# A change to a kernel

A Trainium2 kernel in Tile. Each change is traced through the code before it is run; then its result is given, and at the end why.

## The inputs

From the reference program:

~~~python
kernel_name = 'mk_gnn_resnorm_d4_gnn_r32_69cb88'
~~~

The reference program's inputs, by name, type and shape:

~~~text
x: float32 [3125, 128]
src: int32 [103125]
dst: int32 [103125]
edge_weight: float32 [103125]
L0_gnn_weight: float32 [128, 128]
L0_gnn_b: float32 [128]
L1_gnn_W: float32 [128, 128]
L1_gnn_att_src: float32 [4, 32]
L1_gnn_att_dst: float32 [4, 32]
L1_gnn_gat_bias: float32 [128]
L1_gnn_skip_W: float32 [128, 128]
L1_gnn_skip_b: float32 [128]
L1_gnn_ln_g: float32 [128]
L1_gnn_ln_b: float32 [128]
L2_gnn_Wq: float32 [128, 128]
L2_gnn_Wk: float32 [128, 128]
L2_gnn_Wv: float32 [128, 128]
L2_gnn_Wo: float32 [128, 128]
L3_gnn_w1_l: float32 [128, 256]
L3_gnn_w1_r: float32 [128, 256]
L3_gnn_b1: float32 [256]
L3_gnn_w2_l: float32 [256, 128]
L3_gnn_w2_r: float32 [256, 128]
L3_gnn_b2: float32 [128]
~~~

## The kernel

This version passes the check below. Parts that the changes do not touch are left out, as marked.

~~~python
from contextlib import ExitStack
import concourse.bass as bass
from concourse import mybir
from concourse.masks import make_identity
from concourse._compat import with_exitstack
F32 = mybir.dt.float32
BF16 = mybir.dt.bfloat16
F16 = mybir.dt.float16
F32R = mybir.dt.float32r
I32 = mybir.dt.int32
AF = mybir.ActivationFunctionType
OP = mybir.AluOpType
AX = mybir.AxisListType
PSUM = bass.MemoryType.PSUM
P = 128
N = 3125
NB = 25
NP = NB * P
NF = N // P
NR = N - NF * P
E = 103125
# ... lines 22 to 28 left out
H, C = 4, 32
# ... lines 30 to 34 left out
):
    nc = tc.nc
    cst = ctx.enter_context(tc.tile_pool(name="cst", bufs=1))
# ... lines 38 to 41 left out
    ident = cst.tile([P, P], F32, name="ident")
# ... lines 43 to 55 left out
    def after_all(d, those):
        for e in those:
            info = mybir.DependencyInfo(mybir.DependencyClass.Sync, mybir.DependencyReason.DATA)
            tc.add_manual_dep(d.ins, e.ins.name, info, reason="additions to the table")
    with ExitStack() as st:
        ep = st.enter_context(tc.tile_pool(name="ep", bufs=1))
# ... lines 62 to 70 left out
        rest = E - full
# ... lines 72 to 102 left out
        g_row = row("g_row", l1_g, P)
        b_row = row("b_row", l1_b, P)
# ... lines 105 to 159 left out
    def copy(o, i):
        evac[0] ^= 1
        if evac[0]:
            nc.scalar.copy(o, i)
        else:
            nc.vector.tensor_copy(o, i)
    def transposed(ps, o, i):
        for b0, n in GB:
# ... lines 168 to 172 left out
        for b0, n in GB:
# ... lines 174 to 181 left out
        for b0, n in GB:
# ... lines 183 to 191 left out
    def layer_norm(o, i):
        with tc.tile_pool(name="ln", bufs=1) as lp:
            bs = lp.tile([P, NB, 6], F32, name="bs")
            mv = lp.tile([P, NB, 2], F32, name="mv")
# ... lines 196 to 199 left out
            sd = lp.tile([P, NB], F32, name="sd")
# ... lines 201 to 205 left out
    with ExitStack() as st:
        fp = st.enter_context(tc.tile_pool(name="fp0", bufs=1))
        cp = st.enter_context(tc.tile_pool(name="cp0", bufs=2))
        ps = st.enter_context(tc.tile_pool(name="ps0", bufs=1, space=PSUM))
        ap = st.enter_context(tc.tile_pool(name="ap0", bufs=1, space=PSUM))
        xT = fp.tile([P, NP], F32, name="xT")
# ... lines 212 to 228 left out
    with ExitStack() as st:
        lp = st.enter_context(tc.tile_pool(name="lp1", bufs=1))
        asr = lp.tile([P, H, NP], F32, name="asr")
        adc = lp.tile([P, NB, H], F32, name="adc")
        with tc.tile_pool(name="fp1", bufs=1) as fp, tc.tile_pool(name="ps1", bufs=4, space=PSUM) as ps:
            xT = fp.tile([P, NP], F32, name="xT")
# ... lines 235 to 250 left out
        cp = st.enter_context(tc.tile_pool(name="cp1", bufs=2))
        sp = st.enter_context(tc.tile_pool(name="sp1", bufs=3))
        ps = st.enter_context(tc.tile_pool(name="ps1b", bufs=4, space=PSUM))
# ... lines 254 to 320 left out
    with ExitStack() as st:
        lp = st.enter_context(tc.tile_pool(name="lp2", bufs=1))
        qT = lp.tile([P, NP], F32, name="qT")
        kT = lp.tile([P, NP], F32, name="kT")
        with tc.tile_pool(name="fp2", bufs=1) as fp, tc.tile_pool(name="ps2", bufs=4, space=PSUM) as ps:
            xT = fp.tile([P, NP], F32, name="xT")
# ... lines 327 to 332 left out
        cp = st.enter_context(tc.tile_pool(name="cp2", bufs=2))
        sp = st.enter_context(tc.tile_pool(name="sp2", bufs=3))
        ps = st.enter_context(tc.tile_pool(name="ps2b", bufs=3, space=PSUM))
        ss = st.enter_context(tc.tile_pool(name="ss2", bufs=3, space=PSUM))
        ap = st.enter_context(tc.tile_pool(name="ap2", bufs=2, space=PSUM))
        for i in range(NB):
# ... lines 339 to 357 left out
            nc.vector.reciprocal(z, z)
            acc = ap.tile([P, 512], F32, name="acc")
            ct = cp.tile([P, NB, P], F32, name="ct")
            for b0, n in GB:
                tr = ps.tile([P, 512], F32, name="tr")
                for k in range(n):
                    nc.tensor.transpose(tr[:, k * P : (k + 1) * P], cc[:, (b0 + k) * P : (b0 + k + 1) * P], ident)
                copy(ct[:, b0 : b0 + n, :].rearrange("p b d -> p (b d)"), tr[:, : n * P])
            nc.sync.dma_start(ctd[:, :, i * P : (i + 1) * P].rearrange("b p d -> p b d"), ct)
            for b0, n in GB:
                tr = ps.tile([P, 512], F32, name="tr")
                for k in range(n):
                    nc.tensor.transpose(tr[:, k * P : (k + 1) * P], t[:, (b0 + k) * P : (b0 + k + 1) * P], ident)
                eT = sp.tile([P, 512], F32, name="eT")
# ... lines 372 to 378 left out
    with ExitStack() as st:
        fp = st.enter_context(tc.tile_pool(name="fp3", bufs=1))
        cp = st.enter_context(tc.tile_pool(name="cp3", bufs=3))
        ps = st.enter_context(tc.tile_pool(name="ps3", bufs=1, space=PSUM))
        ap = st.enter_context(tc.tile_pool(name="ap3", bufs=1, space=PSUM))
        rdeg = fp.tile([P, NB], F32, name="rdeg")
        nc.vector.tensor_scalar(rdeg, deg, 1.0, None, OP.max)
        nc.vector.reciprocal(rdeg, rdeg)
        rdr = fp.tile([P, NP], F32, name="rdr")
        for b0, n in GB:
            t = ps.tile([P, 512], F32, name="tr")
            for k in range(n):
                nc.tensor.transpose(t[:, k * P : (k + 1) * P], rdeg[:, b0 + k : b0 + k + 1].to_broadcast([P, P]), ident)
            copy(rdr[:, b0 * P : (b0 + n) * P], t[:, : n * P])
        def mean(o, i):
            acc = ap.tile([P, len(CH), 512], F32, name="acc")
            for b in range(NB):
                ct = cp.tile([P, NP], F32, name="ct")
                nc.sync.dma_start(ct, ctd[b])
                for k, (c, n) in enumerate(CH):
                    nc.tensor.matmul(acc[:, k, :n], i[:, b, :], ct[:, c : c + n], start=(b == 0), stop=(b == NB - 1))
            for k, (c, n) in enumerate(CH):
                nc.vector.tensor_tensor(o[:, c : c + n], acc[:, k, :n], rdr[:, c : c + n], OP.mult)
        xT = fp.tile([P, NP], F32, name="xT")
        transposed(ps, xT, x)
        aT = fp.tile([P, NP], F32, name="aT")
        mean(aT, x)
        uT = fp.tile([P, 2, NP], F32, name="uT")
        for f in range(2):
            for c, n in CH:
                t = ps.tile([P, 512], F32, name="tr")
                nc.tensor.matmul(t[:, :n], w1l[:, f * P : (f + 1) * P], aT[:, c : c + n], start=True, stop=False)
                nc.tensor.matmul(t[:, :n], w1r[:, f * P : (f + 1) * P], xT[:, c : c + n], start=False, stop=True)
                nc.scalar.activation(uT[:, f, c : c + n], t[:, :n], AF.Relu, bias=b1[:, f : f + 1])
        for b0, n in GB:
# ... lines 414 to 421 left out
        vT = fp.tile([P, NP], F32, name="vT")
# ... lines 423 to 434 left out
ER = 816
# ... lines 436 to 453 left out
QG = [(0, 12), (12, 13)]
GN = 13
LN = N - (NB - 1) * P
GT = [(0, 4), (4, 4), (8, 4), (12, 4), (16, 4), (20, 2), (22, 2), (24, 1)]
NE = N + 1
CN = [(c, min(512, NE - c)) for c in range(0, NE, 512)]
# ... lines 460 to 465 left out
):
    nc = tc.nc
    cst = ctx.enter_context(tc.tile_pool(name="f_cst", bufs=1))
# ... lines 469 to 472 left out
    ident = cst.tile([P, P], F32, name="f_ident")
    make_identity(nc, ident)
    ident_b = cst.tile([P, P], BF16, name="ident_b")
    nc.vector.tensor_copy(ident_b, ident)
    ones = cst.tile([P, P], F32, name="ones")
    nc.vector.memset(ones, 1.0)
# ... lines 479 to 484 left out
    def copy(o, i):
        rr[0] ^= 1
        if rr[0]:
            nc.scalar.copy(o, i)
        else:
            nc.vector.tensor_copy(o, i)
    def load(name, ap, shape):
        t = cst.tile(shape, F32, name=name)
        with tc.issue_after(x_load.ins):
# ... lines 494 to 499 left out
    def split3(pool, o, i, shape, name, room=None):
        nc.scalar.copy(o(0), i)
        t = pool.tile(room or shape, F32, name=name + "1")[:, 0 : shape[1]]
        nc.vector.tensor_tensor(t, i, o(0), OP.subtract)
        nc.scalar.copy(o(1), t)
        nc.vector.tensor_tensor(t, t, o(1), OP.subtract)
# ... lines 506 to 508 left out
    zero = ctx.enter_context(ExitStack())
    zps = zero.enter_context(tc.tile_pool(name="f_zps", bufs=1, space=PSUM))
    front = ctx.enter_context(ExitStack())
    kp = front.enter_context(tc.tile_pool(name="kp", bufs=2))
    op_ = front.enter_context(tc.tile_pool(name="f_oh", bufs=2))
    of_ = front.enter_context(tc.tile_pool(name="f_of", bufs=4))
    ep = front.enter_context(tc.tile_pool(name="f_ep", bufs=1))
    three = ctx.enter_context(ExitStack())
# ... lines 517 to 521 left out
    with ExitStack() as st:
# ... lines 523 to 527 left out
        rest = E - full * ER
        for t, v, pad, eng in ((dst_i, dst, 8000, nc.sync), (src_i, src, 0, nc.scalar), (w_f, ew, 0, nc.sync)):
# ... lines 530 to 533 left out
            eng.dma_start(t[full : full + 1, 0:rest], v[full * ER : E].rearrange("(p k) -> p k", p=1))
# ... lines 535 to 548 left out
        nc.vector.tensor_copy(diff[:, 0:1], ident[:, 0:1])
        nc.vector.tensor_tensor(diff[:, 1:], ident[:, 1:], ident[:, 0 : P - 1], OP.subtract)
# ... lines 551 to 577 left out
        nc.vector.tensor_tensor(less, wr[:, :, 0:RR], thr[:, :, None].to_broadcast([P, NG, RR]), OP.is_lt)
        cnt = ea.tile([P, NG], F32, name="cnt")
        nc.vector.tensor_reduce(cnt, less, AX.X, OP.add)
        nc.vector.tensor_tensor(cnt, cnt, wr[:, :, RR], OP.add)
        nc.vector.tensor_scalar(cnt, cnt, 1.0, 0.0, OP.subtract, OP.max)
# ... lines 583 to 585 left out
    for g in range(NG):
# ... lines 587 to 591 left out
        egs.append(eg)
    nc.gpsimd.memset(x[:, NF, :], 0.0)
    with tc.issue_after(td_store.ins):
        x_load = nc.sync.dma_start(x[:, 0:NF, :], x_in[0 : NF * P, :].rearrange("(b p) d -> p b d", p=P))
    nc.sync.dma_start(x[0:NR, NF, :], x_in[NF * P : N, :])
    def columns_of(g):
        eg = egs[g]
        kic = ep.tile([P, EW], F32, name="kic")
        nc.vector.tensor_scalar(
            kic.rearrange("p (a k) -> p a k", k=16), eg[:, :, 0, :], thr[:, g : g + 1], None, OP.subtract
# ... lines 602 to 608 left out
    def keys_of(kid, kic, wei):
# ... lines 610 to 615 left out
        for h in range(2):
            nc.tensor.transpose(t[:, h, :], kid[:, h * P : (h + 1) * P], ident)
            nc.tensor.transpose(t[:, 2 + h, :], kic[:, h * P : (h + 1) * P], ident)
        nc.scalar.copy(k_, t)
        t = cps.tile([P, 4, P], F32, name="t", tag="cw")
        for h in range(2):
            nc.tensor.transpose(t[:, h, :], wei[:, h * P : (h + 1) * P], ident)
        nc.scalar.activation(w_, t[:, 0:2, :], AF.Copy, scale=WS)
        def each(i, h):
            return i[:, h, :].rearrange("p (b w) -> p b w", w=BW)
        def pairs(i, h):
            return each(i, h)[:, :, :, None].to_broadcast([P, P // BW, BW, 2])
# ... lines 628 to 632 left out
        for h in range(2):
            nc.vector.tensor_tensor(each(wt, h), each(w_, h), w2[0][:, :, h, :, 0], OP.subtract)
# ... lines 635 to 637 left out
    def in_two(w_):
# ... lines 639 to 641 left out
        nc.gpsimd.tensor_scalar(u, u, WS, None, OP.subtract)
        nc.gpsimd.tensor_tensor(u, u, w_, OP.subtract)
# ... lines 644 to 657 left out
    g_row = row("f_g_row", l1_g, P)
    b_row = row("f_b_row", l1_b, P)
    att = cst.tile([P, 2 * H], F32, name="f_att")
    nc.gpsimd.memset(att, 0.0)
    for s, a in enumerate((l1_as, l1_ad)):
        for h in range(H):
            with tc.issue_after(x_load.ins):
# ... lines 665 to 680 left out
    for i in range(NL * WN, NP, 10):
        with tc.issue_after(x_load.ins):
            nc.sync.dma_start(wd[i : i + 10, :].rearrange("i k -> (i k)").rearrange("(p k) -> p k", p=P), none)
    def products_of_weights():
        nc.gpsimd.tensor_tensor(both, gb_row, sb_row, OP.add)
        tw = {}
        for name, w in (("l1", l1_wt), ("q", wqt), ("k", wkt), ("v", wvt)):
            t = zps.tile([P, P], F32, name="trw", tag="acc3")
            nc.tensor.transpose(t, w, ident)
# ... lines 690 to 700 left out
    def xw_of(b0, n):
        t = zps.tile([P, 512], F32, name="trx", tag="acc0")
        for k in range(n):
            nc.tensor.transpose(t[:, k * P : (k + 1) * P], x[:, b0 + k, :], ident)
        xT = ep.tile([P, 512], F32, name="f_xTb")
        nc.scalar.copy(xT[:, : n * P], t[:, : n * P])
        t = zps.tile([P, 512], F32, name="trx", tag="acc2")
        for k in range(n):
            nc.tensor.matmul(t[:, k * P : (k + 1) * P], xT[:, k * P : (k + 1) * P], l0_wt, start=True, stop=True)
# ... lines 710 to 712 left out
    def layer_norm(lp, o, i, blocks, scalar=False):
        b0, n = blocks
        bs = lp.tile([P, n, 6], F32, name="bs")
        mv = lp.tile([P, n, 2], F32, name="mv")
        for b in range(n):
            nc.vector.bn_stats(bs[:, b, :], i[:, b0 + b, :])
        for b in range(n):
            nc.vector.bn_aggr(mv[:, b, :], bs[:, b, :])
        sd = lp.tile([P, n], F32, name="sd")
        nc.vector.tensor_scalar(sd, mv[:, :, 1], EPS, None, OP.add)
        nc.scalar.activation(sd, sd, AF.Sqrt)
        nc.vector.reciprocal(sd, sd)
        if scalar:
            ms = lp.tile([P, n], F32, name="ms")
            nc.vector.scalar_tensor_tensor(ms, mv[:, :, 0], -1.0, sd, OP.mult, OP.mult)
            for b in range(n):
                nc.scalar.activation(
                    o[:, b0 + b, :], i[:, b0 + b, :], AF.Identity, bias=ms[:, b : b + 1], scale=sd[:, b : b + 1]
                )
            return
        for b in range(n):
            nc.vector.tensor_scalar(o[:, b0 + b, :], i[:, b0 + b, :], mv[:, b, 0:1], sd[:, b : b + 1], OP.subtract, OP.mult)
    def bias0(acc, n):
        for j in range(n):
            nc.tensor.matmul(acc[:, j, :], ones, l0_br, start=(j == 0), stop=False, skip_group_check=True)
    def adds0(pool, i, accs, blocks):
        b0, n = blocks
        steps = []
        for h in range(0, n, 10):
# ... lines 742 to 746 left out
            for j in range(h, h + m):
                steps.append(lambda j=j, a=cw[:, j - h, :]: nc.tensor.matmul(
# ... lines 749 to 751 left out
        return steps
# ... lines 753 to 762 left out
    sp = front.enter_context(tc.tile_pool(name="f_stg", bufs=2))
    SB = 2
    wv_ = wd.rearrange("(w i) (c d) -> w (i c) d", i=WN, d=P)
    def make(b):
# ... lines 767 to 773 left out
        def twos(k):
            k = k[:, b % 8, :, :, :].rearrange("p q w t -> p (q w) t")
            return k[:, :, None, :].to_broadcast([P, 2 * BW, P // 2, 2])
# ... lines 777 to 782 left out
        for o, k in ((ohd, kd2), (ohc, kc2)):
            for ww in some(0):
                nc.vector.tensor_tensor(
                    packed(o, ww), twos(k)[:, ww],
                    ramp.rearrange("p (a t) -> p a t", t=2)[:, None, :, :].to_broadcast(
# ... lines 788 to 792 left out
        for s in range(2):
# ... lines 794 to 796 left out
            wod.append(f)
# ... lines 798 to 810 left out
    with tc.issue_after(tip[0].ins), tc.issue_after(tip["keys"].ins):
# ... lines 812 to 814 left out
    for b in range(NBT):
# ... lines 816 to 818 left out
        if b % SB == 0:
            cs = sp.tile([P, NB, SB * BW * WN], BF16, name="cs")
            if b + SB == NBT:
                nc.gpsimd.memset(cs[:, :, ((SB - 1) * BW + LW) * WN :], 0.0)
        ws = sp.tile([P, BW, P], F32, name="ws")
        for k in range(0, nw, 4):
# ... lines 825 to 833 left out
            for j in range(4):
                for q in range(2):
                    w = q * BW + k + j
                    for s in range(2):
                        made = nc.tensor.matmul(
# ... lines 839 to 857 left out
        if b == NBT - 1:
            for i in range(0, ZA, 2):
                two = of_.tile([P, 2 * 8, P], F32, name="wod")
                for j in range(2):
                    nc.sync.dma_start(
                        two[:, j * 8 : j * 8 + NB - Z0, :].rearrange("p c d -> p (c d)"),
                        wd[(i + j) * P : (i + j + 1) * P, Z0 * P : NB * P],
                    )
                    extra.append((i + j, two[:, j * 8 : j * 8 + NB - Z0, :]))
# ... lines 867 to 874 left out
        if b == 2:
            with tc.issue_after(made.ins):
# ... lines 877 to 880 left out
            order = ExitStack()
# ... lines 882 to 890 left out
    for a, (b0, n) in zip(acc1, left):
# ... lines 892 to 900 left out
    i0 = (NBT - SB) * BW * WN
# ... lines 902 to 906 left out
    def turned(ps, xT, b0, n, tag="tr"):
        t = ps.tile([P, 512], F32, name="tr", tag=tag)
        for k in range(n):
            nc.tensor.transpose(t[:, k * P : (k + 1) * P], x[:, b0 + k, :], ident)
        copy(xT[:, b0 * P : (b0 + n) * P], t[:, : n * P])
    lp = ctx.enter_context(tc.tile_pool(name="f_p12", bufs=1))
    xT = lp.tile([P, NP], F32, name="f_xT")
    self_ = lp.tile([P, NB, H, C + 1], F32, name="self_")
    vo = self_.rearrange("p b h c -> p b (h c)")
    nq = lp.tile([P, NB], F32, name="nq")
# ... lines 917 to 922 stand in the diff
        due.append((now[0] + k, f))
    def step():
        todo = [f for k, f in due if k <= now[0]]
        due[:] = [(k, f) for k, f in due if k > now[0]]
        for f in todo:
            f()
        now[0] += 1
    def bank():
        return spare[-1]()
    def highest(sp, v, n):
        t = bank()
        nc.tensor.transpose(t[0:n, 0:P], v, ident)
        m = sp.tile([P, 1], F32, name="m_all")
        nc.vector.memset(m, 0.0)
        nc.vector.tensor_reduce(m[0:n, :], t[0:n, 0:P], AX.X, OP.max)
        d = sp.tile([P, 2 * H], F32, name="d_all")[:, 0:n]
        nc.vector.tensor_scalar(d, ident[:, 0:n], m[:, 0:1], None, OP.mult)
        return d
    def spread(d, n, o):
# ... lines 942 to 948 stand in the diff
            nc.vector.bn_stats(bs[:, b, :], i[:, i0 + b, :])
        for b in range(n):
# ... lines 951 to 961 stand in the diff
            nc.scalar.activation(
                o[:, i0 + b, :], i[:, i0 + b, :], AF.Identity, bias=ms[:, b : b + 1], scale=sd[:, b : b + 1]
            )
    def turn4(junk, b0, n):
        def one():
# ... lines 967 to 973 stand in the diff
            for k in range(m):
                b = b0 + k0 + k
                nc.tensor.matmul(t[:, 2 * k * P : 2 * (k + 1) * P], xT[:, b * P : (b + 1) * P], wyv, start=True, stop=True)
            def out_():
                for k in range(m):
                    b = b0 + k0 + k
                    nc.scalar.activation(
                        junk.tile([P, P], BF16, name="junk2"), t[:, 2 * k * P : (2 * k + 1) * P], AF.Square,
                        accum_out=nq[:, b : b + 1],
                    )
                nc.vector.tensor_copy(
# ... lines 985 to 1035 stand in the diff
        sa = l1.tile([P, NB, 2 * H], F32, name="sa")
        nas = l1.tile([P, NB, H], F32, name="nas")
        bas = l1.tile([P, NB, H], F32, name="bas")
        fa = l1.tile([P, 2, NB, H], F32, name="fa")
        fb = l1.tile([P, 2, NB, H], F32, name="fb")
        own1 = l1.tile([P, NB, H], F32, name="own1")
        km = l1.tile([P, H], F32, name="km")
        add_ = dram.tile([H, NP], F32, name="add_")
        nc.gpsimd.memset(vp[:, :, :, 0, V1 - 1 : V1], 1.0)
# ... lines 1045 to 1048 left out
        fp = st.enter_context(tc.tile_pool(name="f_fp1", bufs=2))
        cp = st.enter_context(tc.tile_pool(name="f_cp1", bufs=6))
        mp = st.enter_context(tc.tile_pool(name="f_mp1", bufs=6))
        dp = st.enter_context(tc.tile_pool(name="f_dp1", bufs=2))
        tail = ExitStack()
# ... lines 1054 to 1056 left out
        def scores1(g):
            b0, n = GB[g]
            tag = f"acc{min(g, 2) if b0 < Z0 else 1}"
            turned(zps, xT, b0, n, tag)
            t, a = (t8, b0) if b0 < Z0 else (zps.tile([P, 512], F32, name="tr_s", tag="acc0"), 0)
            for k in range(n):
                nc.tensor.matmul(
                    t[:, (a + k) * 2 * H : (a + k + 1) * 2 * H], xT[:, (b0 + k) * P : (b0 + k + 1) * P], watt,
# ... lines 1065 to 1069 left out
            nc.tensor.matmul(t[0:H, : n * P], watt[:, H:], xT[:, b0 * P : (b0 + n) * P], start=True, stop=True)
            ad = fp.tile([H, 512], F32, name="ad", bufs=1)
# ... lines 1072 to 1078 left out
        def factors(b0, n):
            b = slice(b0, b0 + n)
            kb = km[:, None, :].to_broadcast([P, n, H])
            ta = fp.tile([P, NB, H], F32, name="ta", bufs=1)[:, 0:n]
            nc.vector.tensor_tensor(ta, sa[:, b, 0:H], kb, OP.subtract)
            u = fp.tile([P, NB, H], F32, name="u", bufs=1)[:, 0:n]
            nc.vector.tensor_tensor(u, sa[:, b, H:], kb, OP.add)
            e = fp.tile([P, 2, NB, H], F32, name="e", bufs=1)[:, :, 0:n]
# ... lines 1087 to 1096 left out
        def values(b):
            n = min(2, NB - b)
            t = zps.tile([P, 2, P], F32, name="trw2", tag=f"acc{b // 2 % 2}")
            for k in range(n):
                nc.tensor.matmul(t[:, k, :], xT[:, (b + k) * P : (b + k + 1) * P], l1_wt, start=True, stop=True)
            h_ = t[:, 0:n].rearrange("p b (h c) -> p b h c", c=C)
            v = fp.tile([P, 2, H, 2 * F1], F32, name="v")[:, 0:n]
            for s in range(2):
                nc.vector.tensor_tensor(
                    v[:, :, :, s * F1 : s * F1 + C], h_, fa[:, s, b : b + n, :, None].to_broadcast([P, n, H, C]), OP.mult
                )
                nc.gpsimd.tensor_copy(v[:, :, :, s * F1 + C], fa[:, s, b : b + n])
            nc.gpsimd.tensor_tensor(
                self_[:, b : b + n, :, 0:C], v[:, :, :, 0:C], own1[:, b : b + n, :, None].to_broadcast([P, n, H, C]),
                OP.mult,
            )
            split3(fp, lambda s: vp[:, b : b + n, :, s, 0 : 2 * F1], v, [P, n, H, 2 * F1], "vs", [P, 2, H, 2 * F1])
            for k in range(n):
                nc.vector.tensor_scalar(
                    vp[:, b + k, :, :, 2 * F1 : 3 * F1], vp[:, b + k, :, :, F1 : 2 * F1], -1.0, None, OP.mult
                )
# ... lines 1118 to 1123 stand in the diff
                adr = dp.tile([P, GN * P], F32, name="adr")
                nc.sync.dma_start(
                    adr[:, : n * P],
                    bass.AP(tensor=add_.tensor, offset=add_.offset + h * NP + i0 * P, ap=[[0, P], [1, n * P]]),
                )
                adrs[g, h] = adr
            ct = cp.tile([P, GN * P], BF16, name="ct1")
# ... lines 1131 to 1144 stand in the diff
        keep = {}
        def top():
            heads(t8, 0, Z0)
            ex = fp.tile([P, H], F32, name="ex", bufs=1)
            nc.vector.tensor_reduce(ex, sa[:, 0:Z0, 0:H].rearrange("p b h -> p h b"), AX.X, OP.max)
            keep["d"] = highest(fp, ex, H)
        marks[7] = top
        marks[9] = lambda: (spread(keep["d"], H, km), factors(0, Z0))
        ready = 0
        for i in range(NB):
# ... lines 1155 to 1158 left out
            if i in (19, 21, 23):
                masks(*items[(i - 19) // 2])
            if i >= 13 and i % 2:
                values(ready)
                ready += 2
        tail.close()
        sp = st.enter_context(tc.tile_pool(name="f_sp1", bufs=2))
        later(3, lambda: scores1(Z0 // 4))
        later(5, lambda: scores1(Z0 // 4 + 1))
        later(7, lambda: factors(Z0, NB - Z0))
        for g, (b0, n) in enumerate(left):
            end0(acc1[g], b0, n)
        def in_range():
# ... lines 1172 to 1188 stand in the diff
                return acc[k // 2][:, k % 2 * HW : (k % 2 + 1) * HW].rearrange("p (s c) -> p s c", s=3)[:, :, a:z]
            nc.tensor.matmul(
# ... lines 1191 to 1197 stand in the diff
        def skips(b, last):
            n = min(4, last - b)
            t = bank()
            for k in range(n):
# ... lines 1202 to 1213 stand in the diff
            pool = lp if last else sp
            nz = pool.tile([P, GN, PW], F32, name="nz")[:, 0:n]
            for k in range(0, n, 2):
                m = min(2, n - k)
                nc.vector.tensor_reduce(
                    nz[:, k : k + m], acc[k // 2][:, 0 : m * HW].rearrange("p (b s c) -> p b c s", s=3, c=PW), AX.X, OP.add
                )
            hi = nz[:, :, 0:F1]
            lo = nz[:, :, F1 : 2 * F1]
            fbb = [fb[:, s, i0 : i0 + n, h, None].to_broadcast([P, n, F1]) for s in range(2)]
# ... lines 1224 to 1226 left out
            nc.gpsimd.tensor_tensor(hi, hi, self_[:, i0 : i0 + n, h, :], OP.add)
            if h == 0:
                nc.gpsimd.tensor_copy(deg[:, i0 : i0 + n], nz[:, :, 2 * F1])
            def quotients():
                rz = pool.tile([P, GN], F32, name="rz")[:, 0:n]
                nc.vector.tensor_scalar(rz, hi[:, :, C], 1e-38, None, OP.max)
                nc.vector.reciprocal(rz, rz)
                nc.gpsimd.tensor_tensor(
                    hi[:, :, 0:C], hi[:, :, 0:C], rz[:, :, None].to_broadcast([P, n, C]), OP.mult
# ... lines 1236 to 1252 stand in the diff
            if (g, h, c) == (1, 0, 0):
                zero.close()
                ap = st.enter_context(tc.tile_pool(name="f_ap1", bufs=1, space=PSUM))
                spare.append(lambda: ap.tile([P, 512], F32, name="few"))
            if c == 0:
                if g == 0:
                    acc = [zps.tile([P, 512], F32, name="acc1", tag=f"acc{k}") for k in (3, 4, 2)]
# ... lines 1260 to 1290 stand in the diff
    cb3 = ctx.enter_context(tc.tile_pool(name="f_cb3", bufs=4))
    ips = {}
    def in_parts(g, i):
        n = GB[g][1]
        o = p3.tile([P, n, 2, P], F32R, name=f"ip{g}")
        nc.scalar.copy(o[:, :, 0, :], i)
        nc.vector.tensor_tensor(o[:, :, 1, :], i, o[:, :, 0, :], OP.subtract)
        return o
    turns3 = [0]
    early = {}
    def loaded(i):
        t = cb3.tile([P, CW], BF16, name="ct3", bufs=5)
        w = 1
        for d in i.shape[1:]:
            w *= d
        o = t[:, 0:w]
        if len(i.shape) == 3:
            o = o.rearrange("p (b n) -> p b n", b=i.shape[1])
        nc.sync.dma_start(o, i)
        return t, w
    def widened(t, w, on_v=2):
        o = cb3.tile([P, CW], F32R, name="cr3")
        turns3[0] += 1
        if turns3[0] % on_v == 0:
# ... lines 1315 to 1321 left out
    with ExitStack() as st:
        l2 = st.enter_context(tc.tile_pool(name="f_lp2", bufs=1))
        yT = l2.tile([P, NP], F32, name="yT")
        cp = st.enter_context(tc.tile_pool(name="f_cp2", bufs=3))
        ss = st.enter_context(tc.tile_pool(name="f_ss2", bufs=3, space=PSUM))
        ap = st.enter_context(tc.tile_pool(name="f_ap2", bufs=1, space=PSUM))
        spare.append(lambda: ss.tile([P, 512], F32, name="s"))
        ends.append(l2)
        def turned_y(a, n):
            t = bank()
            nc.tensor.matmul(t[:, :n], wyv[:, 0:P], xT[:, a : a + n], start=True, stop=True)
            copy(yT[:, a : a + n], t[:, :n])
        def degrees():
            nc.vector.tensor_scalar(rdeg, deg, 1.0, None, OP.max)
            nc.vector.reciprocal(rdeg, rdeg)
            rd_ = dram.tile([NB, P], F32, name="rd_")
            t = bank()
            nc.tensor.transpose(t[0:NB, 0:P], rdeg, ident)
# ... lines 1340 to 1343 left out
        items = [(q, c) for q in range(len(QG)) for c in range(NB)]
        es = {}
        split = QG[1][0] * P
        def scores(q, c):
            i0, n = QG[q]
            w = min(n * P, N - i0 * P)
            ct = cp.tile([P, 13 * P], BF16, name="ct2")
            nc.sync.dma_start(ct[:, :w], ctd[c, :, i0 * P : i0 * P + w])
# ... lines 1352 to 1354 left out
            for a, m in SN[q]:
                s = ss.tile([P, 512], F32, name="s")
                nc.tensor.matmul(
                    s[:, :m], xT[:, c * P : (c + 1) * P], yT[:, i0 * P + a : i0 * P + a + m], start=True, stop=True
                )
                nc.scalar.activation(e[:, a : a + m], s[:, :m], AF.Exp, bias=nm[:, q : q + 1], scale=scale)
                nc.vector.tensor_tensor(e[:, a : a + m], e[:, a : a + m], ct[:, a : a + m], OP.mult)
            es[q, c] = e
        def products2(acc, q, c, k):
            nc.tensor.matmul(
                acc[k // 3][:, (k % 3) * (P + 1) : (k % 3 + 1) * (P + 1)], es[q, c][:, k * P : (k + 1) * P],
                vo[:, c, 0 : P + 1], start=(c == 0 and k % 3 == 0),
                stop=(c == NB - 1 and (k % 3 == 2 or k == QG[q][1] - 1)), skip_group_check=True,
            )
        def finish2(q):
            i0, n = QG[q]
            halves = [(i0, n // 2), (i0 + n // 2, n - n // 2)]
            keep = {}
            def one(h):
                keep[h] = norm1(ends[-1], r, *halves[h])
                later(1, lambda: two(h))
            def two(h):
                norm2(keep[h], x, r, *halves[h])
                if h == 0:
                    later(1, lambda: one(1))
                elif q == 0:
                    for g in range(3):
                        later(1 + g, lambda g=g: ips.update({g: in_parts(g, x[:, 4 * g : 4 * g + 4, :])}))
            if q == 0:
                later(1, lambda: one(0))
# ... lines 1385 to 1388 left out
        scores(*items[0])
        acc = None
        for x_, (q, c) in enumerate(items):
# ... lines 1392 to 1394 left out
            step()
# ... lines 1396 to 1407 left out
            if x_ + 1 < len(items):
                scores(*items[x_ + 1])
# ... lines 1410 to 1412 left out
            elif c == NB - 1:
# ... lines 1414 to 1418 left out
                for k0 in range(0, n, 3):
# ... lines 1420 to 1423 left out
                    nc.vector.reciprocal(z[:, 0:m], z[:, 0:m])
# ... lines 1425 to 1432 left out
    HB = 3
    HC = 3
    with ExitStack() as st:
        fp = st.enter_context(tc.tile_pool(name="f_fp3", bufs=1))
        lp = st.enter_context(tc.tile_pool(name="f_lp3", bufs=2))
        ps = st.enter_context(tc.tile_pool(name="f_ps3", bufs=1, space=PSUM))
        ap = st.enter_context(tc.tile_pool(name="f_ap3", bufs=1, space=PSUM))
        aT = fp.tile([P, NP], F32, name="f_aT")
        uT = fp.tile([P, 2, NP], F32, name="f_uT")
# ... lines 1442 to 1446 left out
        def add1(ct, b, k):
            for s in range(2):
                done = nc.tensor.matmul(
                    acc[k][:, : CN[k][1]], ips[b // 4][:, b % 4, s, :], ct, start=(b == 0 and s == 0),
# ... lines 1451 to 1453 left out
        for b in range(NB - HB):
            for h in range(2):
                ct = early[b, h] if b < 2 else widened(*loaded(half3(b, h)))
                for k in ((0, 1, 2), (3, 4, 5, 6))[h]:
                    a = CN[k][0] - h * CN[3][0]
                    done = add1(ct[:, a : a + CN[k][1]], b, k)
            if 3 <= b < 17 and b % 2:
                with tc.issue_after(done.ins):
                    turned(ps, xT, *GB[(b - 3) // 2])
            if b == 18:
                sd = fp.tile([P, 2], F32, name="f_sumdeg")
                nc.vector.tensor_reduce(sd[:, 0:1], deg, AX.X, OP.add)
                nc.vector.tensor_reduce(sd[:, 1:2], whole.rearrange("p h k -> p (h k)"), AX.X, OP.add)
                t = ps.tile([P, 512], F32, name="tr")
                nc.tensor.matmul(t[:, 0:2], ones, sd, start=True, stop=True)
# ... lines 1469 to 1475 left out
        def hidden(k):
            c, n = CN[k]
            for f in range(2):
                t = ap.tile([P, 512], F32, name=f"acc3_{k}") if f == 0 else ps.tile([P, 512], F32, name="tr")
                nc.tensor.matmul(t[:, :n], w1l[:, f * P : (f + 1) * P], aT[:, c : c + n], start=True, stop=False)
                nc.tensor.matmul(t[:, :n], w1r[:, f * P : (f + 1) * P], xT[:, c : c + n], start=False, stop=True)
# ... lines 1482 to 1500 left out
        for k in range(K + 3):
            if k < K:
                c, n = CN[k]
                ct = widened(*loaded(ctd[NB - HB : NB, :, c : c + n].rearrange("b p n -> p b n")))
                for b in range(HB):
                    add1(ct[:, b * n : (b + 1) * n], NB - HB + b, k)
# ... lines 1507 to 1513 left out
        mv = fp.tile([P, NB, 2], F32, name="mv3")
        sg = {}
        by = {}
        def add2(acc, ct, b):
            for p in range(2):
                nc.tensor.matmul(
                    acc, ups[b // 4][:, b % 4, p, :], ct, start=(b == 0 and p == 0), stop=(b == NB - 1 and p == 1)
# ... lines 1521 to 1527 left out
        def turned_back(c, n):
# ... lines 1529 to 1531 left out
            for j in range(m):
                w = min(P, n - j * P)
                nc.tensor.transpose(t[0:w, j, :], sg[c][:, j * P : j * P + w], ident)
# ... lines 1535 to 1539 left out
        def moments(b, n):
# ... lines 1541 to 1543 left out
            ] + [lambda j=j: nc.vector.bn_aggr(mv[:, b + j, :], bs[:, j, :]) for j in range(n)]
        def some(name, n, d=F32):
            return lp.tile([P, 13], d, name=name)[:, 0:n]
        def root(b0, n, again):
            va = some("var3", n)
            sd = some("sd3", n)
            nc.vector.tensor_scalar(va, mv[:, b0 : b0 + n, 1], EPS, None, OP.add)
            nc.scalar.activation(sd, va, AF.Sqrt)
            if again:
                nc.scalar.activation(some("back3", 1), deg[:, 0:1], AF.Sigmoid)
            return b0, n, sd
        def factors3(b0, n, sd):
            ms = some("ms3", n)
            nc.vector.reciprocal(sd, sd)
            nc.vector.scalar_tensor_tensor(ms, mv[:, b0 : b0 + n, 0], -1.0, sd, OP.mult, OP.mult)
            for j in range(n):
                by[b0 + j] = sd[:, j : j + 1], ms[:, j : j + 1]
        def scaled(b0, n, on_v=False):
            for b in range(b0, b0 + n):
                sd, ms = by[b]
                if on_v:
                    nc.vector.tensor_scalar(x[:, b, :], r[:, b, :], sd, ms, OP.mult, OP.add)
                else:
                    nc.scalar.activation(x[:, b, :], r[:, b, :], AF.Identity, bias=ms, scale=sd)
# ... lines 1568 to 1597 left out
        after = iter(())
        first = [(bank3(k - 1, CN[k][1]), *CN[k]) for k in (1, 2, 3)]
        for b in range(NB):
            ct = widened(*loaded(ctd[b, :, CN[1][0] : CN[4][0]]))
            for acc, c, n in first:
                a = c - CN[1][0]
                add2(acc, ct[:, a : a + n], b)
        after = finish3(first)
        then = [(bank3(k - 1, CN[k][1]), *CN[k]) for k in (4, 5, 6)]
        for b in range(NB):
            ct = widened(*loaded(ctd[b, :, CN[4][0] : NE]), 3)
            for acc, c, n in then:
                a = c - CN[4][0]
                add2(acc, ct[:, a : a + n], b)
# ... lines 1612 to 1614 left out
        after = finish3(then)
        halves = [(bank3(6, 256), 0, 256), (bank3(0, 256), 256, 256)]
        held = []
        for b0 in (0, 3, 6, 9, 12, 13, 16, 19, 22):
            m = 1 if b0 == NB - HD - 1 else TW
            ct = widened(*loaded(ctd[b0 : b0 + m, :, 0:512].rearrange("b p n -> p b n")))
            if b0 >= NB - HD:
                held += [(b0 + j, ct[:, j * 512 : (j + 1) * 512]) for j in range(m)]
                continue
            for j in range(m):
                for acc, c, n in halves:
                    add2(acc, ct[:, j * 512 + c : j * 512 + c + n], b0 + j)
# ... lines 1627 to 1630 left out
        with tc.manual_schedule(engines={mybir.EngineType.DVE, mybir.EngineType.Activation}):
            one, two = halves
            for b, ct in held:
                add2(one[0], ct[:, 0:256], b)
            sigmoid(*one, nc.vector)
            for b, ct in held[: TW * 3]:
                add2(two[0], ct[:, 256:512], b)
            turned_back(0, 256)
            for b, ct in held[TW * 3 :]:
                add2(two[0], ct[:, 256:512], b)
            sigmoid(*two, nc.vector)
# ... lines 1642 to 1644 left out
            nc.scalar.activation(some("root3", 1), deg[:, 0:1], AF.Sqrt)
# ... lines 1646 to 1666 left out
def kernel(**inputs):
# ... lines 1668 to 1673 left out
    for name in _INS:
        a = _np.ascontiguousarray(inputs[name])
        arrays[f"in_{name}_dram"] = a
        args.append(nc.dram_tensor(f"in_{name}_dram", a.shape, mybir.dt.from_np(a.dtype), kind="ExternalInput").ap())
    for i, (shape, dtype) in enumerate(_OUTS):
        dt = mybir.dt.from_np(_np.dtype(dtype))
        args.append(nc.dram_tensor(f"out_{i}_dram", shape, dt, kind="ExternalOutput").ap())
# ... lines 1681 to 1684 left out
~~~

## The check

Each version is built for the chip and then run in the instruction-level simulator with its race detector on. The run must end, and the outputs must be finite and agree with the reference within bounds. A version can fail by a data race, a semaphore race, a deadlock, NaN or inf, wrong values, a read of memory that it has not written, or a refusal by the build. The simulator fills memory that was never written with NaN and refuses most reads of bytes that still belong to an earlier tile. Tile gives a tile its slot at its first write; tiles of one tag take their slots in the order in which the code first writes them, while other ready work may be reordered; a deadlock over slots is found when the kernel is built. The race detector takes semaphore waits and drains, with what follows from them, as order. Queue order serves between TensorE's matmuls and transposes, except in the row-tile case below; on another engine it does not order a compute instruction's write after an earlier compute instruction's read, whatever the distance. It also counts as data races, when nothing orders them, two engines on one PSUM bank and 32-partition quadrant, reads included; two matmuls from different row tiles of one tiling mode into one bank and quadrant; and two Pool instructions in which different Q7 cores both read or both write the same 16 partitions, the cores being counted from each operand's start partition. A wait on an engine's compute instruction covers its earlier compute instructions. Most reads of SBUF or PSUM bytes last written under another tensor's name are refused, padding included.

## Change 1, to the kernel above

~~~diff
--- before.py
+++ after.py
@@ -917,6 +917,7 @@
     nm = lp.tile([P, len(QG)], F32, name="f_nm")
     due = []
     now = [0]
+    lag = [1]
     spare = []
     ends = []
     def later(k, f):
@@ -942,7 +943,22 @@
         t = bank()
         nc.tensor.matmul(t[:, 0:n], ones, d, start=True, stop=True)
         nc.vector.tensor_copy(o, t[:, 0:n])
-    def norm1(sp, i, i0, n):
+    def most(sp, v, n, then):
+        t = bank()
+        nc.tensor.transpose(t[0:n, 0:P], v, ident)
+        def seen():
+            m = sp.tile([P, 1], F32, name="m_all")
+            nc.vector.memset(m, 0.0)
+            nc.vector.tensor_reduce(m[0:n, :], t[0:n, 0:P], AX.X, OP.max)
+            d = sp.tile([P, 2 * H], F32, name="d_all")[:, 0:n]
+            nc.vector.tensor_scalar(d, ident[:, 0:n], m[:, 0:1], None, OP.mult)
+            later(1, lambda: widely(d))
+        def widely(d):
+            t = bank()
+            nc.tensor.matmul(t[:, 0:n], ones, d, start=True, stop=True)
+            later(lag[0], lambda: then(t[:, 0:n]))
+        later(lag[0], seen)
+    def moments1(sp, i, i0, n):
         bs = sp.tile([P, 13, 6], F32, name="bs1")[:, 0:n]
         mv = sp.tile([P, 13, 2], F32, name="mv1")[:, 0:n]
         for b in range(n):
@@ -951,11 +967,20 @@
             nc.vector.bn_aggr(mv[:, b, :], bs[:, b, :])
         sd = sp.tile([P, 13], F32, name="sd1")[:, 0:n]
         nc.vector.tensor_scalar(sd, mv[:, :, 1], EPS, None, OP.add)
+        return mv, sd
+    def norm1(sp, i, i0, n):
+        mv, sd = moments1(sp, i, i0, n)
         nc.scalar.activation(sd, sd, AF.Sqrt)
         return sp, mv, sd
-    def norm2(state, o, i, i0, n):
+    def norm2(state, o, i, i0, n, on_v=False):
         sp, mv, sd = state
         nc.vector.reciprocal(sd, sd)
+        if on_v:
+            for b in range(n):
+                nc.vector.tensor_scalar(
+                    o[:, i0 + b, :], i[:, i0 + b, :], mv[:, b, 0:1], sd[:, b : b + 1], OP.subtract, OP.mult
+                )
+            return
         ms = sp.tile([P, 13], F32, name="ms1")[:, 0:n]
         nc.vector.scalar_tensor_tensor(ms, mv[:, :, 0], -1.0, sd, OP.mult, OP.mult)
         for b in range(n):
@@ -967,7 +992,7 @@
             t = bank()
             for k in range(n):
                 nc.tensor.transpose(t[:, k * P : (k + 1) * P], x[:, b0 + k, :], ident)
-            later(1, lambda: copy(xT[:, b0 * P : (b0 + n) * P], t[:, 0 : n * P]))
+            later(lag[0], lambda: copy(xT[:, b0 * P : (b0 + n) * P], t[:, 0 : n * P]))
         def two(k0):
             m = min(2, n - k0)
             t = bank()
@@ -985,51 +1010,70 @@
                     vo[:, b0 + k0 : b0 + k0 + m, 0:P],
                     t[:, 0 : 2 * m * P].rearrange("p (b t d) -> p b t d", t=2, d=P)[:, :, 1, :],
                 )
-            later(1, out_)
+            later(lag[0], out_)
         return one, two
     def bound2(sp, q):
         i0, n = QG[q]
         mq = sp.tile([P, 1], F32, name="mq")
         nc.vector.tensor_reduce(mq, nq[:, i0 : i0 + n], AX.X, OP.max)
-        d = highest(sp, mq, 1)
-        def rest():
+        def rest(t):
             mm = sp.tile([P, 1], F32, name="mm")
-            spread(d, 1, mm)
-            nc.scalar.activation(mm, mm, AF.Sqrt)
+            nc.scalar.activation(mm, t, AF.Sqrt)
             nc.vector.tensor_scalar(nm[:, q : q + 1], mm, -1.0001, None, OP.mult)
-        later(1, rest)
-    def finish1(sp, i0, n, gap, turns_at, bounds):
-        rs = r[:, i0 : i0 + n, :]
-        xs = x[:, i0 : i0 + n, :]
+        later(1, lambda: most(sp, mq, 1, rest))
+    def finish1(sp, i0, n, gap, on_v):
         keep = {}
         def first_norm():
-            keep["a"] = norm1(sp, r, i0, n)
-            later(gap[0], first_scale)
+            keep["a"] = moments1(sp, r, i0, n)
+            later(gap, first_root)
+        def first_root():
+            nc.scalar.activation(keep["a"][1], keep["a"][1], AF.Sqrt)
+            later(gap, first_scale)
         def first_scale():
-            norm2(keep["a"], r, r, i0, n)
-            nc.gpsimd.tensor_tensor(rs, rs, g_row[:, None, :].to_broadcast([P, n, P]), OP.mult)
-            nc.gpsimd.tensor_tensor(rs, rs, b_row[:, None, :].to_broadcast([P, n, P]), OP.add)
-            nc.gpsimd.tensor_tensor(rs, rs, xs, OP.add)
-            later(gap[1], second_norm)
+            mv, sd = keep["a"]
+            nc.vector.reciprocal(sd, sd)
+            for b in range(n):
+                i = r[:, i0 + b, :]
+                nc.vector.scalar_tensor_tensor(i, i, mv[:, b, 0:1], g_row, OP.subtract, OP.mult)
+                nc.vector.scalar_tensor_tensor(i, i, sd[:, b : b + 1], x[:, i0 + b, :], OP.mult, OP.add)
+            later(1, second_norm)
         def second_norm():
-            keep["b"] = norm1(sp, r, i0, n)
-            later(gap[0], second_scale)
-        def second_scale():
-            norm2(keep["b"], x, r, i0, n)
-            nc.gpsimd.memset(vo[:, i0 : i0 + n, P : P + 1], 1.0)
-            k = gap[2]
-            for b in range(0, n, 4):
-                m = min(4, n - b)
-                one, two = turn4(sp, i0 + b, m)
+            keep["b"] = moments1(sp, r, i0, n)
+            later(gap, second_root)
+        def second_root():
+            sd = keep["b"][1]
+            nc.scalar.activation(sd, sd, AF.Sqrt)
+            later(gap, lambda: norm2((sp, *keep["b"]), x, r, i0, n, on_v))
+        first_norm()
+    def turns1(sp, i0, n, each):
+        steps = []
+        for b in range(0, n, 4):
+            m = min(4, n - b)
+            one, two = turn4(sp, i0 + b, m)
+            steps.append(one)
+            steps.append(lambda two=two: two(0))
+            if m > 2:
+                steps.append(lambda two=two: two(2))
+        steps[0]()
+        for k, f in enumerate(steps[1:]):
+            later((k + 1) * each, f)
+    def turns2(sp, i0, n):
+        for b in range(0, n, 4):
+            m = min(4, n - b)
+            one, two = turn4(sp, i0 + b, m)
+            k = b // 4 * 3
+            if k:
                 later(k, one)
-                later(k + turns_at[0], lambda two=two: two(0))
-                if m > 2:
-                    later(k + turns_at[1], lambda two=two: two(2))
-                k += turns_at[2]
-            later(k, lambda: nc.gpsimd.tensor_tensor(xs, xs, xs, OP.add))
-            for q in bounds:
-                later(k + 1, lambda q=q: bound2(sp, q))
-        first_norm()
+            else:
+                one()
+            for a in range(0, m, 2):
+                later(k + 2, lambda two=two, a=a: two(a))
+    def doubled(i0, n):
+        nc.gpsimd.memset(vo[:, i0 : i0 + n, P : P + 1], 1.0)
+        for k in range(0, n, 3):
+            m = min(3, n - k)
+            xs = x[:, i0 + k : i0 + k + m, :]
+            later(k // 3, lambda xs=xs: nc.gpsimd.tensor_tensor(xs, xs, xs, OP.add))
     with ExitStack() as st:
         l1 = st.enter_context(tc.tile_pool(name="f_lp1", bufs=1))
         vp = l1.tile([P, NB, H, 3, V1], BF16, name="vp")
@@ -1118,6 +1162,7 @@
         items = [(g, h, c) for g in range(len(IG)) for h in range(H) for c in range(NB)]
         adrs = {}
         ready_ = {}
+        pins = {}
         def masks(g, h, c):
             i0, n = IG[g]
             if c == 0:
@@ -1131,14 +1176,14 @@
             nc.sync.dma_start(ct[:, : n * P], ctd[c, :, i0 * P : (i0 + n) * P])
             m = mp.tile([P, GN * P], BF16, name="cm")
             if c % 5 == 2:
-                nc.vector.scalar_tensor_tensor(
+                pins["v"] = nc.vector.scalar_tensor_tensor(
                     m[:, : n * P], adrs[g, h][:, : n * P], nas[:, c, h : h + 1], ct[:, : n * P], OP.is_gt, OP.mult
                 )
             else:
-                nc.scalar.activation(
+                pins["a"] = nc.scalar.activation(
                     m[:, : n * P], adrs[g, h][:, : n * P], AF.Relu, bias=bas[:, c, h : h + 1], scale=UP
                 )
-                nc.vector.tensor_tensor(m[:, : n * P], m[:, : n * P], ct[:, : n * P], OP.min)
+                pins["v"] = nc.vector.tensor_tensor(m[:, : n * P], m[:, : n * P], ct[:, : n * P], OP.min)
             ready_[g, h, c] = (ct, m)
         spare.append(lambda: zps.tile([P, 512], F32, name="few", tag="acc1"))
         marks = {3: lambda: scores1(0), 4: lambda: (scores1(1), scores1(2)), 5: lambda: scores1(3), 6: lambda: scores1(4)}
@@ -1172,17 +1217,16 @@
             ex = fp.tile([P, 2 * H], F32, name="ex2", bufs=1)
             nc.vector.tensor_reduce(ex[:, 0:H], sa[:, :, 0:H].rearrange("p b h -> p h b"), AX.X, OP.max)
             nc.vector.tensor_reduce(ex[:, H:], nas.rearrange("p b h -> p h b"), AX.X, OP.max)
-            d = highest(fp, ex, 2 * H)
-            def rest():
+            def rest(t):
                 ka = fp.tile([P, 2 * H], F32, name="ka", bufs=1)
-                spread(d, 2 * H, ka)
+                nc.vector.tensor_copy(ka, t)
                 nc.vector.tensor_tensor(ka[:, 0:H], ka[:, 0:H], km, OP.subtract)
                 nc.vector.tensor_scalar(ka[:, 0:H], ka[:, 0:H], 2.0, None, OP.mult)
                 nc.vector.tensor_tensor(ka[:, H:], ka[:, H:], km, OP.add)
                 sm = fp.tile([P, 1], F32, name="sm", bufs=1)
                 nc.vector.tensor_reduce(sm, ka, AX.X, OP.max)
                 nc.vector.tensor_scalar(good[:, 0:1], sm, GA, None, OP.is_le)
-            later(1, rest)
+            later(1, lambda: most(fp, ex, 2 * H, rest))
         def products(acc, g, h, c, k):
             ct, m = ready_[g, h, c]
             def out_(a, z):
@@ -1191,7 +1235,7 @@
                 out_(F1, PW), ct[:, k * P : (k + 1) * P], vp[:, c, h, :, 2 * F1 : V1],
                 start=(c == 0 and k % 2 == 0), stop=False, skip_group_check=True,
             )
-            nc.tensor.matmul(
+            pins["p"] = nc.tensor.matmul(
                 out_(0, 2 * F1), m[:, k * P : (k + 1) * P], vp[:, c, h, :, 0 : 2 * F1],
                 start=False, stop=(c == NB - 1 and (k % 2 == 1 or k == IG[g][1] - 1)), skip_group_check=True,
             )
@@ -1202,12 +1246,12 @@
                 nc.tensor.matmul(
                     t[:, k * P : (k + 1) * P], xT[:, (b + k) * P : (b + k + 1) * P], l1_swt, start=True, stop=True
                 )
-            later(1, lambda: nc.vector.tensor_tensor(
+            later(lag[0], lambda: nc.vector.tensor_tensor(
                 r[:, b : b + n, :], t[:, 0 : n * P].rearrange("p (b d) -> p b d", d=P),
                 both[:, None, :].to_broadcast([P, n, P]), OP.add,
             ))
             if b + n < last:
-                later(3, lambda: skips(b + n, last))
+                later(lag[0] + 1, lambda: skips(b + n, last))
         def sums(acc, g, h):
             i0, n = IG[g]
             last = (g, h) == (len(IG) - 1, H - 1)
@@ -1236,17 +1280,22 @@
                 )
                 rh = r[:, i0 : i0 + n, h * C : (h + 1) * C]
                 nc.gpsimd.tensor_tensor(rh, rh, hi[:, :, 0:C], OP.add)
-                if h < H - 1:
-                    return
                 if last:
-                    later(1, lambda: finish1(ends[-1], i0, n, (1, 3, 1), (2, 3, 3), (1,)))
-                    return
-                for b in range(0, n, 4):
-                    later(6 + 4 * b, lambda b=b: finish1(
-                        ends[-1], i0 + b, min(4, n - b), (2, 6, 3), (2, 4, 6), (0,) if b + 4 >= n else ()
-                    ))
-            later(1 if last else 6 if g or h else 16, quotients)
+                    later(1, lambda: finish1(ends[-1], i0, n, 1, True))
+                    later(8, lambda: turns2(ends[-1], i0, n))
+                    later(9, lambda: doubled(i0, n))
+                    later(21, lambda: bound2(ends[-1], 1))
+            def finished():
+                for k, b in enumerate(range(0, n, 4)):
+                    later(15 * k, lambda b=b: finish1(sp, i0 + b, min(4, n - b), 2, False))
+                    later(15 * k + 12, lambda b=b: turns1(sp, i0 + b, min(4, n - b), 5))
+                later(58, lambda: doubled(i0, n))
+                later(57, lambda: bound2(sp, 0))
+            later(1 if last else 9 if g or h else 18, quotients)
+            if (g, h) == (0, H - 1):
+                later(20, finished)
         ends.append(sp)
+        made = 3
         acc = None
         for x_, (g, h, c) in enumerate(items):
             i0, n = IG[g]
@@ -1260,31 +1309,44 @@
                     acc += [zpp.tile([P, 512], F32, name="acc1", tag=k) for k in ("tr_sa", "left0", "left1")]
                 else:
                     acc = [ap.tile([P, 512], F32, name=f"acc1_{k}") for k in range((n + 1) // 2)]
-            if (g, h, c) in ((0, 1, 2), (1, 0, 8)):
+            if (g, h, c) == (0, 1, 0):
+                lag[0] = 4
+            if (g, h, c) in ((0, 1, 0), (1, 0, 1)):
                 later(0, lambda: skips(i0, i0 + n))
             if (g, h, c) == (0, 2, 12):
                 later(0, in_range)
-            step()
+            if x_ % 5 == 4 and 2 <= x_ // 10 <= 9:
+                b = (x_ - 24) // 5 * 2
+                if b < NB:
+                    xs = x[:, b : min(b + 2, NB), :]
+                    nc.gpsimd.tensor_tensor(xs, xs, b_row[:, None, :].to_broadcast([P, xs.shape[1], P]), OP.add)
+            with ExitStack() as behind:
+                if x_ >= NB:
+                    for i in pins.values():
+                        behind.enter_context(tc.issue_after(i.ins))
+                step()
             if g == 0 and h == 0 and ready < NB and ready <= c + 4:
                 values(ready)
                 ready += 2
-            for y_ in range(max(3, x_ + 2), min(x_ + 3, len(items))):
-                masks(*items[y_])
+            while made < min(x_ + (3 if x_ < 20 else 4), len(items)):
+                masks(*items[made])
+                made += 1
             if x_ < 2:
                 for k in range(8):
                     products(acc, g, h, c, k)
                 for k in range(8, n):
                     for c_ in range(2 * c):
                         products(acc, g, h, c_, k)
-            elif c < NB - 2:
+            elif c < NB - 3:
                 for k in range(n):
                     products(acc, g, h, c, k)
             elif c == NB - 1:
                 for k in range(0, n, 2):
-                    for c_ in (NB - 2, NB - 1):
+                    for c_ in range(NB - 3, NB):
                         for k_ in range(k, min(k + 2, n)):
                             products(acc, g, h, c_, k_)
                 sums(acc, g, h)
+        lag[0] = 1
     p3 = ctx.enter_context(tc.tile_pool(name="f_p3", bufs=1))
     rdeg = p3.tile([P, NB], F32, name="f_rdeg")
     rdr = p3.tile([P, NP], F32, name="f_rdr")
~~~

### Trace

1. Hunks in order.
   - `lag=[1]` is added.
   - `most` is a delayed form of `highest` plus `spread`. It uses `bank()` twice and the tiles `m_all` and `d_all`.
   - `norm1` is split into `moments1` and a root. `norm2` gains `on_v`.
   - `turn4` delays its evacuations by `lag`.
   - `bound2` goes through `most` and writes `nm[:, q]`.
   - `finish1` is rewritten. `turns1`, `turns2` and `doubled` are new, on `x`, `xT`, `vo` and `nq`.
   - `pins` collects instructions, and `in_range` uses `most`.
   - `skips` is delayed by `lag`. `quotients` and `finished` are rescheduled.
   - The item loop sets `lag=4`, adds `b_row` into `x`, wraps `step` in `issue_after`, makes masks one item earlier and defers products of three columns.

2. Mask slots: do six buffers suffice for `cm` and `ct1`? At x_=24, `made < 28` makes item 27. Items 22, 23 and 24 still await products at `c == NB - 1`, so the live items are 22 to 27, which is six. Item 27 takes item 21's slot, and 21 < NB-3=22, so its products were issued at x_=21. At x_=0 `made` is 3 and the bound is 3, so nothing is made. At x_=20 items 22 and 23 are made. The sequence has no gap, and the slots fit exactly.

3. `issue_after`: can it close a cycle? At step x_, pins are the mask of item x_+2 and the last product already issued. That mask needs the slot of item x_-4, whose products precede it in the code (at a head's end, item 27 needs item 21). Every edge points to earlier code, so no cycle appears.

4. `b_row` into `x`: at x_=24, 29, ..., 84, b is 0, 2, ..., 24. At x_=89, b=26 and is skipped, so each block is added once, the last alone. `scores1` for the late groups reads `x` at steps 3 and 5, before 24. `first_scale` then computes (r-mean)*g, times sd, plus x+b. This equals the old sum. `scalar_tensor_tensor` on VectorE with SBUF operands is used elsewhere.

5. Bank reuse in the first group: `skips` runs at 25, 30 and 35, with outputs at 29, 34 and 39. The first `quotients` runs at 25+18=43. `in_range` starts at 62, `most` at 63, `seen` at 67, `widely` at 68 and `rest` at 72. Each tile is read before the next bank is taken. In the second group `skips` runs at 101, 106, 111 and 116, with the last output at 120. Its first `quotients` is at 134, so that order holds.

6. `finished` for blocks 0 to 11: it runs at 120. The first `finish1` is due 120 but is queued inside that step, so it runs at 121. Roots come at 123, scale at 125, moments at 126, root at 128 and `x` at 130. `turns1` starts at 132: transpose 132, copy 136, products 137 and 142, outputs 141 and 146. The other two start at 147 and 162, and the last output is at 176. `bound2` at 177 reads complete `nq`, and `nm[:, 0]` is written at 187, before step 200. `doubled` starts at 178, after the last transpose. This group is sound.

7. Last group, base time: `sums` at x_=199 runs after its step, so `now` is 200 and `quotients` is due 201. The layer-2 loop has one printed `step()` per item, so its item x_ steps at 200+x_. From 201, `finish1` is at 202: root 203, scale 204, moments 205, root 206 and `x` at 207. `turns2` is at 209, `doubled` at 210 and `bound2` at 222.

8. `turns2` over blocks 12 to 24: `one` runs at 209, 212, 215 and 218, for blocks 12-15, 16-19, 20-23 and 24. The `two` calls run at 211, 214, 217 and 220, with the last output at 221. Does `xT` arrive in time? Block 12 is copied at 210 and `scores(0, 12)` follows step 211. Block 24 is copied at 219 and needed after 223. These close.

9. `doubled(12, 13)` at 210: it queues `later(k // 3, ...)` for k=0, 3, 6, 9 and 12. The k=0 chunk (blocks 12-14) is due 210 and runs at 211. Blocks 15-17 run at 211, 18-20 at 212, 21-23 at 213 and 24 at 214. Does any transpose of `x` come later? Blocks 16-19 are transposed at 212, when 16 and 17 are already twice their value. Blocks 20-23 at 215 and 24 at 218 are doubled too. Tile keeps this program order, so `xT`, and from it `vo`, `nq` and the scores, take doubled data. The removed code doubled only after every turn. This is a certain value fault.

10. `nm[:, 1]`: `bound2` at 222 reduces `nq`. `later(1, ... most)` gives 223. `lag[0]` is back to 1, so `seen` is at 224, `widely` at 225 and `rest` at 226, which writes `nm[:, 1:2]`. Who reads it first? `scores(*items[x_ + 1])` at x_=24 is `scores(1, 0)`, issued after step 224, with `bias=nm[:, q : q + 1]`. The removed path ran `bound2` at 221 and its `rest` at 222, so the write came first. Now the first read of column 1 precedes its only printed write by two steps. Tile orders by program accesses, so the later write becomes a write after read and does not supply the value.

11. Could a left-out line save it? Lines 1392-1394 and 1396-1407 are left out. The printed code shows no other write of `nm` and one `step()` per item. `nm` lives in `f_p12`, in SBUF that was never written under its name.

12. Weighing: slots, issue edges, bank order and the early `b_row` additions all close. Two faults remain in the last group. The doubled transposes give finite wrong values, visible only when outputs are compared. The bias read of `nm[:, 1]` at the start of the second query group touches bytes that nothing has written under that name, and the simulator meets it during the run. The forecast is a stop on that read, with wrong values behind it if left-out lines fill `nm` earlier.

Verdict before the run: it reads memory that it has not written, or goes out of bounds (chance of passing: 4 in 100).

### Result

The version read memory that it had not written, or went out of bounds.

~~~text
RuntimeError: Attempt to read data for sbuf tensor f_nm_6452 (id: 404) accessed memory that's potentially conflicting with
  - ohd_5844 (line 772, id: 373)
~~~

## Trying a fix

Step 10 found it: the refused bytes of `f_nm`, last held by `ohd`, are column 1. Four steps separate `bound2` from that write, so `bound2` must start sooner and lose one step. Step 9's early doubling needs its own delay, leaving the `vo` memset early.

~~~diff
--- before.py
+++ after.py
@@ -1021,5 +1021,5 @@
             nc.scalar.activation(mm, t, AF.Sqrt)
             nc.vector.tensor_scalar(nm[:, q : q + 1], mm, -1.0001, None, OP.mult)
-        later(1, lambda: most(sp, mq, 1, rest))
+        most(sp, mq, 1, rest)
     def finish1(sp, i0, n, gap, on_v):
         keep = {}
@@ -1069,10 +1069,10 @@
             for a in range(0, m, 2):
                 later(k + 2, lambda two=two, a=a: two(a))
-    def doubled(i0, n):
+    def doubled(i0, n, wait=0):
         nc.gpsimd.memset(vo[:, i0 : i0 + n, P : P + 1], 1.0)
         for k in range(0, n, 3):
             m = min(3, n - k)
             xs = x[:, i0 + k : i0 + k + m, :]
-            later(k // 3, lambda xs=xs: nc.gpsimd.tensor_tensor(xs, xs, xs, OP.add))
+            later(wait + k // 3, lambda xs=xs: nc.gpsimd.tensor_tensor(xs, xs, xs, OP.add))
     with ExitStack() as st:
         l1 = st.enter_context(tc.tile_pool(name="f_lp1", bufs=1))
@@ -1283,7 +1283,7 @@
                 if last:
                     later(1, lambda: finish1(ends[-1], i0, n, 1, True))
-                    later(8, lambda: turns2(ends[-1], i0, n))
-                    later(9, lambda: doubled(i0, n))
-                    later(21, lambda: bound2(ends[-1], 1))
+                    later(7, lambda: turns2(ends[-1], i0, n))
+                    later(9, lambda: doubled(i0, n, 6))
+                    later(20, lambda: bound2(ends[-1], 1))
             def finished():
                 for k, b in enumerate(range(0, n, 4)):
~~~

Turns start at 208, after `x` at 207, and the last `nq` output is at 220. `bound2` at 221 gives `rest` at 224, inside the step before `scores(1, 0)`. Doubling runs at 216 to 220, each chunk after its transpose, the last at 217; the memset stays at 210. The margin on `nm` is zero steps, and the three `s` banks are all held briefly. A race or wrong value hidden by the first stop is the main risk. Chance of passing: 77 in 100.

The patched version passed the check.

The run confirms that the stop on `f_nm` is gone and that the outputs agree; the patched version was not run on a chip. It cures the fault and keeps the change, except that in the last group the turns and `bound2` start one step sooner and the doubling waits, and that `bound2` loses a step, in the first group too. Nothing tested the doubling delay or the other hunks alone. "the refused bytes of `f_nm` [...] are column 1" is inferred: the message names no column.

## Why change 1 failed

The stated check refuses most reads of bytes last written under another tensor's name, and a write that the code places later cannot supply an earlier read. Before the change, the bound was written two steps ahead of `scores(1, 0)`.

Values need a second rule: an in-place update must follow, in program order, every read that wants the old value. The removed code doubled `x` after the last turn.

A chip would be harmed: the code gives `scores(1, 0)` and `scores(1, 1)` a stale bias per partition, which the later write cannot mend (not run).

The trace in hindsight. The forecast was right, and step 10 decided it; its counts, those of the removed path included, hold.

Step 11 is false in "in SBUF that was never written under its name": column 0 is written at 187, as step 6 says; only column 1 was unwritten.

Steps 7 and 11 rested on left-out lines for a single `step()` per item and no other write of `nm`, and the patch's step counts rest on them too. The results fit both.

Step 9's doubling fault recounts: blocks 16 and 17 double at 211 and are transposed at 212. No run shows its effect alone. The patched version lacks it: the chunks double at 216 to 220, each after the transpose of its own blocks.

To carry over. When a chain of deferred callbacks gains stages, count the step of its final write against the step of the first read in the next phase, and recheck every in-place update scheduled beside the same chain.
